# A change to a kernel

A Trainium2 kernel in Tile for eight cores. Each change is traced through the code before it is run; then its result is given, and at the end why.

## The inputs

From the reference program:

~~~python
kernel_name = 'mk_macaron_d1_jaxref_r8_bceeae'
_drawn_inputs = setup_float32
def setup_float32(seed: int=0):
    np.random.seed(seed)
    _w = jnp.asarray
    def _L0_attn_setup():
        import jax, jax.numpy as jnp
        import numpy as np
        B, S, E, H = (2, 256, 128, 16)
        D = E // H
        key = jax.random.key(0)
        ks = jax.random.split(key, 5)
        return {'hidden_states': jax.random.normal(ks[0], (B, S, E), dtype=jnp.float32), 'c_attn_w': jax.random.normal(ks[1], (E, 3 * E), dtype=jnp.float32) * 0.02, 'c_attn_b': jax.random.normal(ks[2], (3 * E,), dtype=jnp.float32) * 0.02, 'c_proj_w': jax.random.normal(ks[3], (E, E), dtype=jnp.float32) * 0.02, 'c_proj_b': jax.random.normal(ks[4], (E,), dtype=jnp.float32) * 0.02}
    _L0_attn_in = _L0_attn_setup()
    def _L0_ffn_setup():
        import jax, jax.numpy as jnp
        import numpy as np
        H, I, E_ROUTED, TOP_K = (128, 352, 7, 2)
        B, S = (4, 256)
        def _expert(h, g, u, d):
            return jnp.einsum('...i,hi->...h', jax.nn.silu(h @ g.T) * (h @ u.T), d)
        key = jax.random.key(0)
        ks = jax.random.split(key, 10)
        sc = 0.02
        return {'x': jax.random.normal(ks[0], (B, S, H), dtype=jnp.float32), 'sg': jax.random.normal(ks[1], (I, H), dtype=jnp.float32) * sc, 'su': jax.random.normal(ks[2], (I, H), dtype=jnp.float32) * sc, 'sd': jax.random.normal(ks[3], (H, I), dtype=jnp.float32) * sc, 'rg': jax.random.normal(ks[4], (E_ROUTED, I, H), dtype=jnp.float32) * sc, 'ru': jax.random.normal(ks[5], (E_ROUTED, I, H), dtype=jnp.float32) * sc, 'rd': jax.random.normal(ks[6], (E_ROUTED, H, I), dtype=jnp.float32) * sc, 'wr': jax.random.normal(ks[7], (E_ROUTED, H), dtype=jnp.float32) * sc, 'rb': jnp.zeros((E_ROUTED,), dtype=jnp.float32)}
    _L0_ffn_in = _L0_ffn_setup()
    _d = {'L0_attn_hidden_states': _L0_attn_in['hidden_states'], 'L0_attn_c_attn_w': _L0_attn_in['c_attn_w'], 'L0_attn_c_attn_b': _L0_attn_in['c_attn_b'], 'L0_attn_c_proj_w': _L0_attn_in['c_proj_w'], 'L0_attn_c_proj_b': _L0_attn_in['c_proj_b'], 'L0_ffn_sg': _L0_ffn_in['sg'], 'L0_ffn_su': _L0_ffn_in['su'], 'L0_ffn_sd': _L0_ffn_in['sd'], 'L0_ffn_rg': _L0_ffn_in['rg'], 'L0_ffn_ru': _L0_ffn_in['ru'], 'L0_ffn_rd': _L0_ffn_in['rd'], 'L0_ffn_wr': _L0_ffn_in['wr'], 'L0_ffn_rb': _L0_ffn_in['rb']}
    _x0 = _d['L0_attn_hidden_states']
    _d['L0_attn_hidden_states'] = jax.random.normal(jax.random.fold_in(jax.random.key(0), 1), (2, 1024, 128), dtype=_x0.dtype)
    del _x0
    return _d
def setup_float32(seed=0):
    import zlib
    import numpy as np
    out = dict(_drawn_inputs(seed))
    spreads = {'L0_ffn_rb': (0.0, 0.8)}
    factors = {'L0_attn_c_attn_w': 8.0,
     'L0_attn_c_attn_b': 8.0,
     'L0_attn_c_proj_w': 8.0,
     'L0_attn_c_proj_b': 2.77,
     'L0_ffn_sg': 5.527,
     'L0_ffn_su': 5.253,
     'L0_ffn_sd': 5.278,
     'L0_ffn_rg': 8.0,
     'L0_ffn_ru': 8.0,
     'L0_ffn_rd': 8.0,
     'L0_ffn_wr': 8.0}
    for name, (base, spread) in spreads.items():
        noise = np.random.default_rng([zlib.crc32(name.encode()), seed]).standard_normal(out[name].shape)
        drawn = base * np.exp(spread * noise) if base else spread * noise
        out[name] = jnp.asarray(drawn.astype(out[name].dtype))
    for name, factor in factors.items():
        out[name] = (out[name] * factor).astype(out[name].dtype)
    return out
def setup_inputs():
    return {k: jnp.asarray(v).astype(jnp.bfloat16) for k, v in setup_float32(0).items()}
~~~

## The kernel

This version passes the check below.

~~~python
import ml_dtypes
import numpy as np
import concourse.bass as bass
from concourse import mybir
BF = mybir.dt.bfloat16
F32 = mybir.dt.float32
HF = mybir.dt.float16
AF = mybir.ActivationFunctionType
ALU = mybir.AluOpType
AX = mybir.AxisListType
ET = mybir.EngineType
E = 128
NH = 16
D = 8
I = 352
NC11 = 11
TOK = 256
EPS = 1e-5
SCALE = 1.0 / float(np.sqrt(np.float32(D)))
def input_shard_spec():
    return {"L0_attn_hidden_states": ("core_a", None, None)}
def _consts():
    p = np.arange(128)
    ident = np.eye(128, dtype=np.float32)
    slot = (p // 8) % 4
    headmask = (slot[:, None] == np.arange(4)[None, :]).astype(np.float32)
    ones_m = np.broadcast_to(
        (np.arange(4)[:, None] == slot[None, :]).astype(np.float32)[None], (128, 4, 128)
    ).reshape(128, 512)
    table = np.concatenate([ident, headmask, np.zeros((128, 4), np.float32), ones_m], axis=1)
    r, tk, pk = p // 32, (p // 16) % 2, p % 16
    kpos = 8 * pk + 2 * r + tk
    q = np.arange(32)
    masks = np.stack(
        [(8 * (q % 16) + 2 * c + q // 16)[None, :] >= kpos[:, None] for c in range(4)], axis=0
    ).astype(np.float32)
    return table.astype(ml_dtypes.bfloat16), masks.astype(ml_dtypes.bfloat16)
def kernel(tc, ins, outs):
    nc = tc.nc
    x_in = ins["L0_attn_hidden_states"]
    wqkv, bqkv = ins["L0_attn_c_attn_w"], ins["L0_attn_c_attn_b"]
    wpj, bpj = ins["L0_attn_c_proj_w"], ins["L0_attn_c_proj_b"]
    sg, su, sd = ins["L0_ffn_sg"], ins["L0_ffn_su"], ins["L0_ffn_sd"]
    rg, ru, rd = ins["L0_ffn_rg"], ins["L0_ffn_ru"], ins["L0_ffn_rd"]
    wr, rb = ins["L0_ffn_wr"], ins["L0_ffn_rb"]
    out = outs[0]
    table_np, masks_np = _consts()
    table_d = nc.inline_tensor(table_np, name="const_table")
    masks_d = nc.inline_tensor(masks_np, name="mask_table")
    with (
        tc.sbuf_pool(name="persist", bufs=1) as pp,
        tc.sbuf_pool(name="work", bufs=3) as wk,
        tc.psum_pool(name="psb", bufs=3) as pb,
        tc.psum_pool(name="psa", bufs=2) as pa,
    ):
        pid = nc.sync.partition_id()
        cq = nc.sync.snap(pid % 4)
        x_sb = pp.tile([128, 2, E], BF, name="x_sb")
        nc.sync.dma_start(
            out=x_sb[:],
            in_=x_in[:, :, :].rearrange("o (p c t) e -> p (o c) t e", t=2, p=128, c=4)[:, bass.ds(cq, 1), :, :]
            .rearrange("p o t e -> p (o t) e"),
        )
        table = pp.tile([128, 648], BF, name="table")
        nc.scalar.dma_start(out=table[:], in_=table_d[:, :])
        ident = table[:, 0:128]
        hmask_bf = table[:, 128:132]
        ones_m = table[:, 136:648].rearrange("p (i e) -> p i e", i=4)
        def load_gu(shared, routed, nm, eng):
            t = pp.tile([128, 2, NC11, E], BF, name=nm)
            eng.dma_start(out=t[0:32, 0], in_=shared[:, :].rearrange("(p c) h -> p c h", p=32))
            eng.dma_start(out=t[32:128, 0], in_=routed[0:3].rearrange("e (p c) h -> (e p) c h", p=32))
            eng.dma_start(out=t[:, 1], in_=routed[3:7].rearrange("e (p c) h -> (e p) c h", p=32))
            return t
        wr_sb = pp.tile([8, E], BF, name="wr_sb")
        nc.scalar.dma_start(out=wr_sb[0:7, :], in_=wr[:, :])
        rb_bc = pp.tile([128, 8], BF, name="rb_bc")
        nc.scalar.dma_start(out=rb_bc[:, 1:8], in_=rb[:].unsqueeze(0).broadcast_to([128, 7]))
        g_nat = load_gu(sg, rg, "g_nat", nc.sync)
        u_nat = load_gu(su, ru, "u_nat", nc.scalar)
        d_nat = pp.tile([128, 8, I], BF, name="d_nat")
        nc.sync.dma_start(out=d_nat[:, 0], in_=sd[:, :])
        nc.sync.dma_start(out=d_nat[:, 1:8], in_=rd[:, :, :].rearrange("e h i -> h e i"))
        mask01 = pp.tile([128, 32], BF, name="mask01")
        nc.sync.dma_start(
            out=mask01[:], in_=masks_d[bass.ds(cq, 1), :, :].rearrange("o p j -> (o p) j")
        )
        wqkv_sb = pp.tile([128, 384], BF, name="wqkv_sb")
        nc.scalar.dma_start(out=wqkv_sb[:], in_=wqkv[:, :])
        wp_sb = pp.tile([128, 128], BF, name="wp_sb")
        nc.scalar.dma_start(out=wp_sb[:], in_=wpj[:, :])
        bq_sb = pp.tile([128, 3], BF, name="bq_sb")
        nc.scalar.dma_start(out=bq_sb[:], in_=bqkv[:].rearrange("(s p) -> p s", s=3), allow_slow_non_contiguous=True)
        pbias = pp.tile([128, 128], BF, name="pbias")
        nc.scalar.dma_start(out=pbias[:], in_=bpj[:].unsqueeze(0).broadcast_to([128, 128]))
        mask8 = pp.tile([128, 8, 16], BF, name="mask8")
        for j in range(4):
            nc.gpsimd.tensor_copy(mask8[:, 2 * j : 2 * j + 2, :], mask01[:].rearrange("p (t q) -> p t q", t=2))
        ident_h = pp.tile([128, 128], HF, name="ident_h")
        nc.vector.tensor_copy(ident_h[:], ident)
        ident_f = pp.tile([128, 128], F32, name="ident_f")
        nc.vector.tensor_copy(ident_f[:], ident)
        hmask = pp.tile([128, 4], F32, name="hmask")
        nc.vector.tensor_copy(hmask[:], hmask_bf)
        mhalf = pp.tile([128, 2], F32, name="mhalf")
        nc.gpsimd.memset(mhalf[:], -0.5)
        iota_i = pp.tile([128, 8], mybir.dt.int32, name="iota_i")
        nc.gpsimd.iota(iota_i[:], pattern=[[1, 8]], base=0, channel_multiplier=0)
        iota_f = pp.tile([128, 8], F32, name="iota_f")
        nc.vector.tensor_copy(iota_f[:], iota_i[:])
        vm = pp.tile([128, 8, 4, 128], HF, name="vm")
        nc.gpsimd.memset(vm[:], 0.0)
        gT = pp.tile([128, 22, 128], BF, name="gT")
        uT = pp.tile([128, 22, 128], BF, name="uT")
        dT = pp.tile([128, 22, 128], BF, name="dT")
        evac_n = [0]
        def evac(dst, src):
            evac_n[0] += 1
            if evac_n[0] % 2:
                nc.vector.tensor_copy(dst, src)
            else:
                nc.scalar.copy(dst, src)
        def wtrans(dst, srcf, lo, hi):
            ps = pb.tile([128, 2048], BF, name="ps_w", tag="big")
            for k in range(lo, hi):
                cols = slice((k - lo) * 128, (k - lo + 1) * 128)
                if srcf is None:
                    for e in range(4):
                        src = d_nat[:, 4 * (k // 11) + e, :].rearrange("h (p c) -> h p c", c=11)[:, :, k % 11]
                        nc.tensor.transpose(
                            ps[32 * e : 32 * e + 32, cols], src, ident, tile_position=(0, 32 * e)
                        )
                else:
                    nc.tensor.transpose(ps[:, cols], srcf(k), ident)
            evac(dst[:, lo:hi, :], ps[:, 0 : (hi - lo) * 128].rearrange("p (k e) -> p k e", e=128))
        def gsrc(k):
            return g_nat[:, k // 11, k % 11, :]
        def usrc(k):
            return u_nat[:, k // 11, k % 11, :]
        def layernorm(xt, dt_out, nm):
            st = wk.tile([128, 2, 6], F32, name=nm + "_st", tag="ln_st")
            mv = wk.tile([128, 2, 2], F32, name=nm + "_mv", tag="ln_mv")
            for t in range(2):
                nc.vector.bn_stats(st[:, t, :], xt[:, t, :])
                nc.vector.bn_aggr(mv[:, t, :], st[:, t, :])
            ve = wk.tile([128, 2], F32, name=nm + "_ve", tag="ln_ve")
            nc.vector.tensor_scalar(ve[:], mv[:, :, 1], EPS, None, ALU.add)
            rs = wk.tile([128, 2], F32, name=nm + "_rs", tag="ln_rs")
            nc.gpsimd.tensor_tensor(rs[:], ve[:], mhalf[:], ALU.pow)
            xn = wk.tile([128, 2, E], dt_out, name=nm + "_xn", tag="ln_xn" + str(dt_out))
            for t in range(2):
                nc.vector.tensor_scalar(
                    xn[:, t, :], xt[:, t, :], mv[:, t, 0:1], rs[:, t : t + 1], ALU.subtract, ALU.mult
                )
            return xn
        wrT = pp.tile([128, 8], F32, name="wrT")
        def prep_wr():
            ps = pb.tile([128, 2048], BF, name="ps_wr", tag="big")
            nc.tensor.transpose(ps[:, 0:7], wr_sb[0:7, :], ident[0:7, 0:7])
            nc.vector.tensor_copy(wrT[:, 0:7], ps[:, 0:7])
        def ffn(xres, nm, out_dt):
            xn = layernorm(xres, F32, nm)
            psx = pb.tile([128, 1024], F32, name=nm + "_psx", tag="big")
            for t in range(2):
                nc.tensor.transpose(psx[:, t * 128 : (t + 1) * 128], xn[:, t, :], ident_f[:])
            xnT_b = wk.tile([128, TOK], HF, name=nm + "_xnTb", tag="xnTb")
            xnT_f = wk.tile([128, TOK], F32, name=nm + "_xnTf", tag="xnTf")
            nc.vector.tensor_copy(xnT_b[:], psx[:, 0:TOK])
            nc.scalar.copy(xnT_f[:], psx[:, 0:TOK])
            psr = pb.tile([128, 1024], F32, name=nm + "_psr", tag="big")
            for t in range(2):
                nc.tensor.matmul(
                    psr[:, t * 8 : t * 8 + 7], xnT_f[:, t * 128 : (t + 1) * 128], wrT[:, 0:7], start=True, stop=True
                )
            lg = wk.tile([128, 2, 8], F32, name=nm + "_lg", tag="lg")
            nc.gpsimd.memset(lg[:, :, 0:1], -3.0e38)
            nc.vector.tensor_tensor(
                lg[:, :, 1:8],
                psr[:, 0:16].rearrange("p (t e) -> p t e", t=2)[:, :, 0:7],
                rb_bc[:, 1:8].unsqueeze(1).broadcast_to([128, 2, 7]),
                ALU.add,
            )
            m8 = wk.tile([128, 2, 8], F32, name=nm + "_m8", tag="m8")
            ix = wk.tile([128, 2, 8], mybir.dt.uint32, name=nm + "_ix", tag="ix")
            for t in range(2):
                nc.vector.max(m8[:, t, :], lg[:, t, :])
                nc.vector.max_index(ix[:, t, :], m8[:, t, :], lg[:, t, :])
            ixf = wk.tile([128, 2, 2], F32, name=nm + "_ixf", tag="ixf")
            nc.vector.tensor_copy(ixf[:], ix[:, :, 0:2])
            dlt = wk.tile([128, 2], F32, name=nm + "_dl", tag="dlt")
            nc.vector.tensor_tensor(dlt[:], m8[:, :, 0], m8[:, :, 1], ALU.subtract)
            th = wk.tile([128, 2], F32, name=nm + "_th", tag="th")
            nc.scalar.activation(th[:], dlt[:], AF.Tanh, scale=0.5)
            wh = wk.tile([128, 2, 2], F32, name=nm + "_wh", tag="wh")
            nc.vector.tensor_scalar(wh[:, 0, :], th[:], 0.25, 0.25, ALU.mult, ALU.add)
            nc.vector.tensor_scalar(wh[:, 1, :], th[:], -0.25, 0.25, ALU.mult, ALU.add)
            w1 = wk.tile([128, 2, 8], F32, name=nm + "_w1", tag="w1")
            w2 = wk.tile([128, 2, 8], F32, name=nm + "_w2", tag="w2")
            wt = wk.tile([128, 2, 8, 32], HF, name=nm + "_wt", tag="wt")
            for t in range(2):
                nc.vector.tensor_scalar(
                    w1[:, t, :], iota_f[:], ixf[:, t, 0:1], wh[:, 0, t : t + 1], ALU.is_equal, ALU.mult
                )
                nc.vector.tensor_scalar(
                    w2[:, t, :], iota_f[:], ixf[:, t, 1:2], wh[:, 1, t : t + 1], ALU.is_equal, ALU.mult
                )
            nc.vector.memset(w1[:, :, 0:1], 0.5)
            for t in range(2):
                nc.vector.tensor_tensor(
                    wt[:, t],
                    w1[:, t, :].unsqueeze(2).broadcast_to([128, 8, 32]),
                    w2[:, t, :].unsqueeze(2).broadcast_to([128, 8, 32]),
                    ALU.add,
                )
            psw = pb.tile([128, 1024], F32, name=nm + "_psw", tag="big")
            for ab in range(2):
                for t in range(2):
                    nc.tensor.matmul(
                        psw[:, ab * 256 + t * 128 : ab * 256 + (t + 1) * 128],
                        wt[:, t, 4 * ab : 4 * ab + 4, :].rearrange("p e q -> p (e q)"),
                        ident_h[:],
                        start=True,
                        stop=True,
                    )
            wb = wk.tile([128, 2, TOK], HF, name=nm + "_wb", tag="wb")
            nc.vector.tensor_copy(wb[:], psw[:, 0:512].rearrange("p (a t) -> p a t", a=2))
            y = [pa.tile([128, 512], F32, name=nm + f"_y{t}", tag="acc") for t in range(2)]
            for pr in range(11):
                ks = (2 * pr, 2 * pr + 1)
                ps = pb.tile([128, 1024], F32, name=nm + "_gu", tag="big")
                for n, k in enumerate(ks):
                    nc.tensor.matmul(ps[:, n * 256 : (n + 1) * 256], gT[:, k, :], xnT_b[:], start=True, stop=True)
                for n, k in enumerate(ks):
                    nc.tensor.matmul(
                        ps[:, 512 + n * 256 : 512 + (n + 1) * 256], uT[:, k, :], xnT_b[:], start=True, stop=True
                    )
                s = wk.tile([128, 2, TOK], HF, name=nm + "_s", tag="ffn_s")
                nc.scalar.activation(s[:], ps[:, 0:512].rearrange("p (n t) -> p n t", n=2), AF.Silu)
                if pr == 5:
                    wv = wb[:]
                else:
                    wv = wb[:, ks[0] // 11, :].unsqueeze(1).broadcast_to([128, 2, TOK])
                sw = wk.tile([128, 2, TOK], HF, name=nm + "_sw", tag="ffn_sw")
                (nc.gpsimd if pr % 3 == 1 else nc.vector).tensor_tensor(sw[:], s[:], wv, ALU.mult)
                h = wk.tile([128, 2, TOK], HF, name=nm + "_h", tag="ffn_h")
                nc.vector.tensor_tensor(h[:], sw[:], ps[:, 512:1024].rearrange("p (n t) -> p n t", n=2), ALU.mult)
                for n, k in enumerate(ks):
                    for t in range(2):
                        nc.tensor.matmul(
                            y[t][:, 0:128],
                            h[:, n, t * 128 : (t + 1) * 128],
                            dT[:, k, :],
                            start=(k == 0),
                            stop=(k == 21),
                        )
            xo = wk.tile([128, 2, E], out_dt, name=nm + "_xo", tag="xo" + str(out_dt))
            for t in range(2):
                nc.vector.tensor_tensor(xo[:, t, :], y[t][:, 0:128], xres[:, t, :], ALU.add)
            return xo
        prep_wr()
        for lo, hi in ((0, 11), (11, 22)):
            wtrans(gT, gsrc, lo, hi)
            wtrans(uT, usrc, lo, hi)
            wtrans(dT, None, lo, hi)
        psq = pb.tile([128, 2048], BF, name="psq", tag="big")
        nc.tensor.transpose(psq[:, 0:128], wqkv_sb[:, 0:128], ident)
        nc.tensor.transpose(psq[:, 128:256], wqkv_sb[:, 128:256], ident)
        wqkT = pp.tile([128, 2, 128], BF, name="wqkT")
        nc.vector.tensor_copy(wqkT[:], psq[:, 0:256].rearrange("p (s e) -> p s e", s=2))
        psq2 = pb.tile([128, 1024], F32, name="psq2", tag="big")
        nc.tensor.matmul(psq2[:, 0:128], wqkT[:, 0, :], wqkT[:, 1, :], start=True, stop=True)
        nc.tensor.matmul(psq2[:, 128:129], wqkT[:, 1, :], bq_sb[:, 0:1], start=True, stop=True)
        wqk = pp.tile([128, 2, 128], BF, name="wqk")
        nc.vector.tensor_copy(wqk[:, 0], psq2[:, 0:128])
        nc.vector.tensor_tensor(wqk[:, 1], psq2[:, 0:128], wqk[:, 0], ALU.subtract)
        bqk = pp.tile([128, 1], F32, name="bqk")
        nc.vector.tensor_tensor(bqk[:], psq2[:, 128:129], bq_sb[:, 1:2], ALU.add)
        psv = pb.tile([128, 1024], F32, name="psv", tag="big")
        nc.tensor.matmul(psv[:, 0:128], bq_sb[:, 2:3].broadcast_to([128, 128]), wp_sb[:], start=True, stop=True)
        bias_o = pp.tile([128, 128], F32, name="bias_o")
        nc.vector.tensor_tensor(bias_o[:], psv[:, 0:128], pbias[:], ALU.add)
        x1 = ffn(x_sb, "f1", F32)
        xn2 = layernorm(x1, HF, "ln2")
        psT = pb.tile([128, 2048], HF, name="psT", tag="big")
        for t in range(2):
            nc.tensor.transpose(psT[:, t * 128 : (t + 1) * 128], xn2[:, t, :], ident_h[:])
        mineT = pp.tile([128, TOK], HF, name="mineT")
        nc.vector.tensor_copy(mineT[:], psT[:, 0:TOK])
        every = pp.tile([128, 8, TOK], HF, name="every")
        with tc.collective(replica_groups=[list(range(8))], shared_outs=[every[:]], sems=1) as cc:
            (recv,) = cc.sems
            inc = cc.remote_dma_broadcast_einops(every[:], mineT[:], remote_sem=recv, repeat="R p f -> S p R f")
            cc.wait_inc(recv, inc, acquire=[every[:]])
        x1b = pp.tile([128, 2, E], F32, name="x1b")
        nc.gpsimd.tensor_tensor(x1b[:], x1[:], bias_o[:].unsqueeze(1).broadcast_to([128, 2, E]), ALU.add)
        psQ = pb.tile([128, 1024], F32, name="psQ", tag="big")
        for z in range(2):
            nc.tensor.matmul(psQ[:, 0:TOK], wqk[:, z, :], mineT[:], start=(z == 0), stop=(z == 1))
        qm = pp.tile([128, 4, TOK], HF, name="qm")
        for i in range(4):
            nc.vector.tensor_scalar(qm[:, i, :], psQ[:, 0:TOK], bqk[:], hmask[:, i : i + 1], ALU.add, ALU.mult)
        bsel = nc.vector.snap(nc.vector.partition_id() // 4)
        kT = pp.tile([128, 8, 8, 16], HF, name="kT")
        nc.vector.tensor_copy(
            kT[:].rearrange("p b r j -> p r b j"),
            every[:, bass.ds(bsel * 4, 4), :].rearrange("p r (t b j) -> p (r t) b j", t=2, b=8),
        )
        def kblk(b, rows=slice(0, 128)):
            return kT[rows, b].rearrange("p r j -> p (r j)")
        psV = pb.tile([128, 1024], F32, name="psV", tag="big")
        for b in range(8):
            nc.tensor.matmul(
                psV[:, b * 128 : (b + 1) * 128], kblk(b), wqkv_sb[:, 256:384], start=True, stop=True
            )
        for i in range(4):
            dst = vm[:].rearrange("p b i (g s d) -> p i s b g d", g=4, s=4)[:, i, i]
            src = psV[:].rearrange("p (b g s d) -> p s b g d", b=8, g=4, s=4)[:, i]
            if i % 2:
                nc.scalar.copy(dst, src)
            else:
                nc.vector.tensor_copy(dst, src)
        attn = pa.tile([128, 512], F32, name="attn", tag="acc")
        sums = pa.tile([128, 512], F32, name="sums", tag="acc")
        banks = [
            [(0, 0), (0, 1)],
            [(0, 2), (0, 3)],
            [(1, 0), (1, 1)],
            [(1, 2), (1, 3)],
            [(2, 0), (2, 1)],
            [(2, 2), (2, 3)],
            [(3, 0), (3, 1), (6, 0), (6, 1)],
            [(3, 2), (3, 3), (6, 2), (6, 3)],
            [(4, 0), (4, 1), (4, 2), (4, 3)],
            [(5, 0), (5, 1), (5, 2), (5, 3), (7, 0), (7, 1), (7, 2), (7, 3)],
        ]
        units = [(bk, gp) for bk in banks for gp in ((0, 1), (2, 3))]
        pts = {}
        def qk(u):
            bk, gp = units[u]
            ps = pb.tile([128, 1024], F32, name="ps_s", tag="big")
            off = 0
            for kb, i in bk:
                w = 256 - 32 * kb
                for n, g in enumerate(gp):
                    nc.tensor.matmul(
                        ps[:, n * 512 + off : n * 512 + off + w],
                        kblk(kb, slice(32 * g, 32 * g + 32)),
                        qm[32 * g : 32 * g + 32, i, :].rearrange("p (t q) -> p t q", t=2)[:, :, 16 * kb : 128],
                        start=True,
                        stop=True,
                    )
                off += w
            pt = wk.tile([128, 2, 512], BF, name="pt", tag="pt", bufs=6)
            nc.scalar.activation(
                pt[:, :, 0:off],
                ps[:].rearrange("p (n w) -> p n w", n=2)[:, :, 0:off],
                AF.Exp,
                scale=SCALE,
            )
            off = 0
            for kb in sorted({kb for kb, _ in bk}):
                m = sum(1 for kk, _ in bk if kk == kb)
                w = 128 - 16 * kb
                strip = pt[:, :, off : off + 2 * m * w].rearrange("p n (j q) -> p n j q", j=2 * m)[:, :, :, 0:16]
                nc.vector.tensor_tensor(
                    strip,
                    strip,
                    mask8[:, 0 : 2 * m, :].unsqueeze(1).broadcast_to([128, 2, 2 * m, 16]),
                    ALU.mult,
                )
                off += 2 * m * w
            pts[u] = pt
        seen = set()
        def pv(u):
            bk = units[u][0]
            off = 0
            for j, (kb, i) in enumerate(bk):
                w = 256 - 32 * kb
                first = u == 0 and j == 0
                last = u == len(units) - 2 and j == len(bk) - 1
                for acc, wgt in ((attn, vm[:, kb, i]), (sums, ones_m[:, i])):
                    for g in range(4):
                        rows = slice(32 * g, 32 * g + 32)
                        nc.tensor.matmul(
                            acc[rows, 0:256].rearrange("p (t q) -> p t q", t=2)[:, :, 16 * kb : 128],
                            wgt[:, rows],
                            pts[u + g // 2][:, g % 2, off : off + w],
                            start=first,
                            stop=last,
                            tile_position=(0, 32 * g),
                        )
                off += w
        with tc.manual_schedule(engines={ET.PE}):
            nu = len(units)
            for u in range(3):
                qk(u)
            for u in range(0, nu, 2):
                for v in (u + 3, u + 4):
                    if v < nu:
                        qk(v)
                pv(u)
        rsum = pp.tile([128, TOK], F32, name="rsum")
        nc.vector.reciprocal(rsum[:], sums[:, 0:TOK])
        attnT = pp.tile([128, TOK], HF, name="attnT")
        nc.vector.tensor_tensor(attnT[:], attn[:, 0:TOK], rsum[:], ALU.mult)
        psO = pb.tile([128, 1024], F32, name="psO", tag="big")
        for t in range(2):
            nc.tensor.matmul(
                psO[:, t * 128 : (t + 1) * 128], attnT[:, t * 128 : (t + 1) * 128], wp_sb[:], start=True, stop=True
            )
        x2 = pp.tile([128, 2, E], F32, name="x2")
        nc.vector.tensor_tensor(x2[:], psO[:, 0:TOK].rearrange("p (t e) -> p t e", t=2), x1b[:], ALU.add)
        x3 = ffn(x2, "f2", BF)
        fin = pp.tile([128, 8, 2 * E], BF, name="fin")
        with tc.collective(replica_groups=[list(range(8))], shared_outs=[fin[:]], sems=1) as cc:
            (recv,) = cc.sems
            inc = cc.remote_dma_broadcast_einops(
                fin[:], x3[:].rearrange("p t e -> p (t e)"), remote_sem=recv, repeat="R p f -> S p R f"
            )
            cc.wait_inc(recv, inc, acquire=[fin[:]])
        ov = out[:, :, :].rearrange("b (p c t) e -> p b (c t e)", t=2, p=128, c=4)
        for b, eng in ((0, nc.sync), (1, nc.scalar)):
            eng.dma_start(out=ov[:, b], in_=fin[:, 4 * b : 4 * b + 4, :].rearrange("p r f -> p (r f)"))
~~~

## The check

Each version is built for the chip and then run in the instruction-level simulator with its race detector on. The run must end, and the outputs must be finite and agree with the reference within bounds. A version can fail by a data race, a semaphore race, a deadlock, NaN or inf, wrong values, a read of memory that it has not written, or a refusal by the build. The simulator fills memory that was never written with NaN and refuses most reads of bytes that still belong to an earlier tile. Tile gives a tile its slot at its first write; tiles of one tag take their slots in the order in which the code first writes them, while other ready work may be reordered; a deadlock over slots is found when the kernel is built.

## Change 1, to the kernel above

~~~diff
--- before.py
+++ after.py
@@ -137,16 +137,19 @@
             return g_nat[:, k // 11, k % 11, :]
         def usrc(k):
             return u_nat[:, k // 11, k % 11, :]
-        def layernorm(xt, dt_out, nm):
+        def ln_stats(xt, nm):
             st = wk.tile([128, 2, 6], F32, name=nm + "_st", tag="ln_st")
             mv = wk.tile([128, 2, 2], F32, name=nm + "_mv", tag="ln_mv")
             for t in range(2):
                 nc.vector.bn_stats(st[:, t, :], xt[:, t, :])
                 nc.vector.bn_aggr(mv[:, t, :], st[:, t, :])
+            rs = wk.tile([128, 2], F32, name=nm + "_rs", tag="ln_rs")
             ve = wk.tile([128, 2], F32, name=nm + "_ve", tag="ln_ve")
             nc.vector.tensor_scalar(ve[:], mv[:, :, 1], EPS, None, ALU.add)
-            rs = wk.tile([128, 2], F32, name=nm + "_rs", tag="ln_rs")
             nc.gpsimd.tensor_tensor(rs[:], ve[:], mhalf[:], ALU.pow)
+            return mv, rs
+        def ln_apply(xt, stats, dt_out, nm):
+            mv, rs = stats
             xn = wk.tile([128, 2, E], dt_out, name=nm + "_xn", tag="ln_xn" + str(dt_out))
             for t in range(2):
                 nc.vector.tensor_scalar(
@@ -158,129 +161,192 @@
             ps = pb.tile([128, 2048], BF, name="ps_wr", tag="big")
             nc.tensor.transpose(ps[:, 0:7], wr_sb[0:7, :], ident[0:7, 0:7])
             nc.vector.tensor_copy(wrT[:, 0:7], ps[:, 0:7])
-        def ffn(xres, nm, out_dt):
-            xn = layernorm(xres, F32, nm)
-            psx = pb.tile([128, 1024], F32, name=nm + "_psx", tag="big")
-            for t in range(2):
-                nc.tensor.transpose(psx[:, t * 128 : (t + 1) * 128], xn[:, t, :], ident_f[:])
+        lg = pp.tile([128, 2, 8], F32, name="lg")
+        nc.gpsimd.memset(lg[:, :, 0:1], -3.0e38)
+        w16 = pp.tile([128, 2, 8], HF, name="w16")
+        nc.gpsimd.memset(w16[:, :, 0:1], 0.5)
+        FU = [list(range(0, 4)), list(range(4, 8)), list(range(8, 11)),
+              list(range(11, 15)), list(range(15, 19)), list(range(19, 22))]
+        def ffn(xres, nm, out_dt, hooks):
+            def hook(key):
+                for fn in hooks.get(key, ()):
+                    fn()
+            stats = ln_stats(xres, nm)
+            xn_h = ln_apply(xres, stats, HF, nm + "h")
+            xn_f = ln_apply(xres, stats, F32, nm + "f")
             xnT_b = wk.tile([128, TOK], HF, name=nm + "_xnTb", tag="xnTb")
             xnT_f = wk.tile([128, TOK], F32, name=nm + "_xnTf", tag="xnTf")
-            nc.vector.tensor_copy(xnT_b[:], psx[:, 0:TOK])
-            nc.scalar.copy(xnT_f[:], psx[:, 0:TOK])
-            psr = pb.tile([128, 1024], F32, name=nm + "_psr", tag="big")
-            for t in range(2):
-                nc.tensor.matmul(
-                    psr[:, t * 8 : t * 8 + 7], xnT_f[:, t * 128 : (t + 1) * 128], wrT[:, 0:7], start=True, stop=True
-                )
-            lg = wk.tile([128, 2, 8], F32, name=nm + "_lg", tag="lg")
-            nc.gpsimd.memset(lg[:, :, 0:1], -3.0e38)
-            nc.vector.tensor_tensor(
-                lg[:, :, 1:8],
-                psr[:, 0:16].rearrange("p (t e) -> p t e", t=2)[:, :, 0:7],
-                rb_bc[:, 1:8].unsqueeze(1).broadcast_to([128, 2, 7]),
-                ALU.add,
-            )
-            m8 = wk.tile([128, 2, 8], F32, name=nm + "_m8", tag="m8")
-            ix = wk.tile([128, 2, 8], mybir.dt.uint32, name=nm + "_ix", tag="ix")
-            for t in range(2):
-                nc.vector.max(m8[:, t, :], lg[:, t, :])
-                nc.vector.max_index(ix[:, t, :], m8[:, t, :], lg[:, t, :])
-            ixf = wk.tile([128, 2, 2], F32, name=nm + "_ixf", tag="ixf")
-            nc.vector.tensor_copy(ixf[:], ix[:, :, 0:2])
-            dlt = wk.tile([128, 2], F32, name=nm + "_dl", tag="dlt")
-            nc.vector.tensor_tensor(dlt[:], m8[:, :, 0], m8[:, :, 1], ALU.subtract)
-            th = wk.tile([128, 2], F32, name=nm + "_th", tag="th")
-            nc.scalar.activation(th[:], dlt[:], AF.Tanh, scale=0.5)
-            wh = wk.tile([128, 2, 2], F32, name=nm + "_wh", tag="wh")
-            nc.vector.tensor_scalar(wh[:, 0, :], th[:], 0.25, 0.25, ALU.mult, ALU.add)
-            nc.vector.tensor_scalar(wh[:, 1, :], th[:], -0.25, 0.25, ALU.mult, ALU.add)
-            w1 = wk.tile([128, 2, 8], F32, name=nm + "_w1", tag="w1")
-            w2 = wk.tile([128, 2, 8], F32, name=nm + "_w2", tag="w2")
-            wt = wk.tile([128, 2, 8, 32], HF, name=nm + "_wt", tag="wt")
-            for t in range(2):
-                nc.vector.tensor_scalar(
-                    w1[:, t, :], iota_f[:], ixf[:, t, 0:1], wh[:, 0, t : t + 1], ALU.is_equal, ALU.mult
-                )
-                nc.vector.tensor_scalar(
-                    w2[:, t, :], iota_f[:], ixf[:, t, 1:2], wh[:, 1, t : t + 1], ALU.is_equal, ALU.mult
-                )
-            nc.vector.memset(w1[:, :, 0:1], 0.5)
-            for t in range(2):
+            wb = wk.tile([128, 2, TOK], HF, name=nm + "_wb", tag="wb")
+            S, U, SW, H = {}, {}, {}, {}
+            def trans_h():
+                px = pa.tile([128, 1024], HF, name=nm + "_pxh", tag="acc")
+                for t in range(2):
+                    nc.tensor.transpose(px[:, t * 128 : (t + 1) * 128], xn_h[:, t, :], ident_h[:])
+                nc.vector.tensor_copy(xnT_b[:], px[:, 0:TOK])
+            def trans_f():
+                px = pa.tile([128, 512], F32, name=nm + "_pxf", tag="acc")
+                for t in range(2):
+                    nc.tensor.transpose(px[:, t * 128 : (t + 1) * 128], xn_f[:, t, :], ident_f[:])
+                nc.scalar.copy(xnT_f[:], px[:, 0:TOK])
+            def router():
+                psr = pa.tile([128, 512], F32, name=nm + "_psr", tag="acc")
+                for t in range(2):
+                    nc.tensor.matmul(
+                        psr[:, t * 8 : t * 8 + 7], xnT_f[:, t * 128 : (t + 1) * 128], wrT[:, 0:7],
+                        start=True, stop=True,
+                    )
                 nc.vector.tensor_tensor(
-                    wt[:, t],
-                    w1[:, t, :].unsqueeze(2).broadcast_to([128, 8, 32]),
-                    w2[:, t, :].unsqueeze(2).broadcast_to([128, 8, 32]),
+                    lg[:, :, 1:8],
+                    psr[:, 0:16].rearrange("p (t e) -> p t e", t=2)[:, :, 0:7],
+                    rb_bc[:, 1:8].unsqueeze(1).broadcast_to([128, 2, 7]),
                     ALU.add,
                 )
-            psw = pb.tile([128, 1024], F32, name=nm + "_psw", tag="big")
-            for ab in range(2):
-                for t in range(2):
-                    nc.tensor.matmul(
-                        psw[:, ab * 256 + t * 128 : ab * 256 + (t + 1) * 128],
-                        wt[:, t, 4 * ab : 4 * ab + 4, :].rearrange("p e q -> p (e q)"),
-                        ident_h[:],
-                        start=True,
-                        stop=True,
-                    )
-            wb = wk.tile([128, 2, TOK], HF, name=nm + "_wb", tag="wb")
-            nc.vector.tensor_copy(wb[:], psw[:, 0:512].rearrange("p (a t) -> p a t", a=2))
-            y = [pa.tile([128, 512], F32, name=nm + f"_y{t}", tag="acc") for t in range(2)]
-            for pr in range(11):
-                ks = (2 * pr, 2 * pr + 1)
-                ps = pb.tile([128, 1024], F32, name=nm + "_gu", tag="big")
-                for n, k in enumerate(ks):
-                    nc.tensor.matmul(ps[:, n * 256 : (n + 1) * 256], gT[:, k, :], xnT_b[:], start=True, stop=True)
-                for n, k in enumerate(ks):
-                    nc.tensor.matmul(
-                        ps[:, 512 + n * 256 : 512 + (n + 1) * 256], uT[:, k, :], xnT_b[:], start=True, stop=True
-                    )
-                s = wk.tile([128, 2, TOK], HF, name=nm + "_s", tag="ffn_s")
-                nc.scalar.activation(s[:], ps[:, 0:512].rearrange("p (n t) -> p n t", n=2), AF.Silu)
-                if pr == 5:
-                    wv = wb[:]
-                else:
-                    wv = wb[:, ks[0] // 11, :].unsqueeze(1).broadcast_to([128, 2, TOK])
-                sw = wk.tile([128, 2, TOK], HF, name=nm + "_sw", tag="ffn_sw")
-                (nc.gpsimd if pr % 3 == 1 else nc.vector).tensor_tensor(sw[:], s[:], wv, ALU.mult)
-                h = wk.tile([128, 2, TOK], HF, name=nm + "_h", tag="ffn_h")
-                nc.vector.tensor_tensor(h[:], sw[:], ps[:, 512:1024].rearrange("p (n t) -> p n t", n=2), ALU.mult)
-                for n, k in enumerate(ks):
+                m8 = wk.tile([128, 2, 8], F32, name=nm + "_m8", tag="m8")
+                ix = wk.tile([128, 2, 8], mybir.dt.uint32, name=nm + "_ix", tag="ix")
+                for t in range(2):
+                    nc.vector.max(m8[:, t, :], lg[:, t, :])
+                dlt = wk.tile([128, 2], F32, name=nm + "_dl", tag="dlt")
+                nc.vector.tensor_tensor(dlt[:], m8[:, :, 0], m8[:, :, 1], ALU.subtract)
+                th = wk.tile([128, 2], F32, name=nm + "_th", tag="th")
+                nc.scalar.activation(th[:], dlt[:], AF.Tanh, scale=0.5)
+                for t in range(2):
+                    nc.vector.max_index(ix[:, t, :], m8[:, t, :], lg[:, t, :])
+                ixf = wk.tile([128, 2, 2], F32, name=nm + "_ixf", tag="ixf")
+                nc.vector.tensor_copy(ixf[:], ix[:, :, 0:2])
+                wh = wk.tile([128, 2, 2], F32, name=nm + "_wh", tag="wh")
+                nc.vector.tensor_scalar(wh[:, 0, :], th[:], 0.25, 0.25, ALU.mult, ALU.add)
+                nc.vector.tensor_scalar(wh[:, 1, :], th[:], -0.25, 0.25, ALU.mult, ALU.add)
+                w12 = wk.tile([128, 2, 2, 8], F32, name=nm + "_w12", tag="w12")
+                for t in range(2):
+                    for z in range(2):
+                        nc.vector.tensor_scalar(
+                            w12[:, z, t, :], iota_f[:], ixf[:, t, z : z + 1], wh[:, z, t : t + 1],
+                            ALU.is_equal, ALU.mult,
+                        )
+                nc.vector.tensor_tensor(w16[:, :, 1:8], w12[:, 0, :, 1:8], w12[:, 1, :, 1:8], ALU.add)
+                wt = wk.tile([128, 16, 32], HF, name=nm + "_wt", tag="wt")
+                nc.vector.tensor_copy(
+                    wt[:], w16[:].rearrange("p t e -> p (t e)").unsqueeze(2).broadcast_to([128, 16, 32])
+                )
+                return wt
+            def spread(wt):
+                psw = pa.tile([128, 512], F32, name=nm + "_psw", tag="acc")
+                for ab in range(2):
                     for t in range(2):
                         nc.tensor.matmul(
-                            y[t][:, 0:128],
-                            h[:, n, t * 128 : (t + 1) * 128],
-                            dT[:, k, :],
-                            start=(k == 0),
-                            stop=(k == 21),
+                            psw[:, ab * 256 + t * 128 : ab * 256 + (t + 1) * 128],
+                            wt[:, 8 * t + 4 * ab : 8 * t + 4 * ab + 4, :].rearrange("p e q -> p (e q)"),
+                            ident_h[:], start=True, stop=True,
                         )
+                nc.scalar.copy(wb[:], psw[:, 0:512].rearrange("p (a t) -> p a t", a=2))
+            def v3(t, n):
+                return t[:, 0 : n * TOK].rearrange("p (n t) -> p n t", n=n)
+            def wview(u, n):
+                return wb[:, FU[u][0] // 11, :].unsqueeze(1).broadcast_to([128, n, TOK])
+            def G(u):
+                n = len(FU[u])
+                ps = pb.tile([128, 1024], F32, name=nm + "_g", tag="big")
+                for j, k in enumerate(FU[u]):
+                    nc.tensor.matmul(ps[:, j * TOK : (j + 1) * TOK], gT[:, k, :], xnT_b[:], start=True, stop=True)
+                S[u] = wk.tile([128, 4, TOK], HF, name=nm + "_s", tag="ffn_s")
+                nc.scalar.activation(S[u][:, 0:n], v3(ps, n), AF.Silu)
+            def UP(u):
+                n = len(FU[u])
+                ps = pb.tile([128, 1024], F32, name=nm + "_u", tag="big")
+                for j, k in enumerate(FU[u]):
+                    nc.tensor.matmul(ps[:, j * TOK : (j + 1) * TOK], uT[:, k, :], xnT_b[:], start=True, stop=True)
+                H[u] = wk.tile([128, 4, TOK], HF, name=nm + "_h", tag="ffn_h", bufs=4)
+                T = wk.tile([128, 4, TOK], HF, name=nm + "_hw", tag="ffn_hw", bufs=4)
+                eng = nc.gpsimd if u in (1, 3, 5) else nc.vector
+                if u < 3:
+                    nc.vector.tensor_tensor(T[:, 0:n], S[u][:, 0:n], v3(ps, n), ALU.mult)
+                    SW[u] = lambda: eng.tensor_tensor(H[u][:, 0:n], T[:, 0:n], wview(u, n), ALU.mult)
+                else:
+                    eng.tensor_tensor(T[:, 0:n], S[u][:, 0:n], wview(u, n), ALU.mult)
+                    nc.vector.tensor_tensor(H[u][:, 0:n], T[:, 0:n], v3(ps, n), ALU.mult)
+            ybox = []
+            def Y(u):
+                if not ybox:
+                    ybox.append(pa.tile([128, 512], F32, name=nm + "_y", tag="acc"))
+                y = ybox[0]
+                for j, k in enumerate(FU[u]):
+                    for t in range(2):
+                        nc.tensor.matmul(
+                            y[:, t * 128 : (t + 1) * 128], H[u][:, j, t * 128 : (t + 1) * 128], dT[:, k, :],
+                            start=(k == 0 and t == 0), stop=(k == 21 and t == 1),
+                        )
+            with tc.manual_schedule(engines={ET.PE}):
+                hook("start")
+                trans_h()
+                hook("xn")
+                G(0)
+                trans_f()
+                hook("g0")
+                G(1)
+                wt = router()
+                UP(0)
+                hook("u0")
+                G(2)
+                UP(1)
+                spread(wt)
+                SW[0]()
+                SW[1]()
+                hook("u1")
+                G(3)
+                UP(2)
+                SW[2]()
+                Y(0)
+                hook("y0")
+                G(4)
+                UP(3)
+                Y(1)
+                hook("y1")
+                G(5)
+                UP(4)
+                Y(2)
+                UP(5)
+                Y(3)
+                Y(4)
+                Y(5)
             xo = wk.tile([128, 2, E], out_dt, name=nm + "_xo", tag="xo" + str(out_dt))
-            for t in range(2):
-                nc.vector.tensor_tensor(xo[:, t, :], y[t][:, 0:128], xres[:, t, :], ALU.add)
+            nc.vector.tensor_tensor(
+                xo[:], ybox[0][:, 0:256].rearrange("p (t e) -> p t e", t=2), xres[:], ALU.add
+            )
             return xo
-        prep_wr()
-        for lo, hi in ((0, 11), (11, 22)):
-            wtrans(gT, gsrc, lo, hi)
-            wtrans(uT, usrc, lo, hi)
-            wtrans(dT, None, lo, hi)
-        psq = pb.tile([128, 2048], BF, name="psq", tag="big")
-        nc.tensor.transpose(psq[:, 0:128], wqkv_sb[:, 0:128], ident)
-        nc.tensor.transpose(psq[:, 128:256], wqkv_sb[:, 128:256], ident)
-        wqkT = pp.tile([128, 2, 128], BF, name="wqkT")
-        nc.vector.tensor_copy(wqkT[:], psq[:, 0:256].rearrange("p (s e) -> p s e", s=2))
-        psq2 = pb.tile([128, 1024], F32, name="psq2", tag="big")
-        nc.tensor.matmul(psq2[:, 0:128], wqkT[:, 0, :], wqkT[:, 1, :], start=True, stop=True)
-        nc.tensor.matmul(psq2[:, 128:129], wqkT[:, 1, :], bq_sb[:, 0:1], start=True, stop=True)
-        wqk = pp.tile([128, 2, 128], BF, name="wqk")
-        nc.vector.tensor_copy(wqk[:, 0], psq2[:, 0:128])
-        nc.vector.tensor_tensor(wqk[:, 1], psq2[:, 0:128], wqk[:, 0], ALU.subtract)
-        bqk = pp.tile([128, 1], F32, name="bqk")
-        nc.vector.tensor_tensor(bqk[:], psq2[:, 128:129], bq_sb[:, 1:2], ALU.add)
-        psv = pb.tile([128, 1024], F32, name="psv", tag="big")
-        nc.tensor.matmul(psv[:, 0:128], bq_sb[:, 2:3].broadcast_to([128, 128]), wp_sb[:], start=True, stop=True)
-        bias_o = pp.tile([128, 128], F32, name="bias_o")
-        nc.vector.tensor_tensor(bias_o[:], psv[:, 0:128], pbias[:], ALU.add)
-        x1 = ffn(x_sb, "f1", F32)
-        xn2 = layernorm(x1, HF, "ln2")
+        def attn_weights():
+            psq = pb.tile([128, 2048], BF, name="psq", tag="big")
+            nc.tensor.transpose(psq[:, 0:128], wqkv_sb[:, 0:128], ident)
+            nc.tensor.transpose(psq[:, 128:256], wqkv_sb[:, 128:256], ident)
+            wqkT = pp.tile([128, 2, 128], BF, name="wqkT")
+            nc.vector.tensor_copy(wqkT[:], psq[:, 0:256].rearrange("p (s e) -> p s e", s=2))
+            psq2 = pb.tile([128, 1024], F32, name="psq2", tag="big")
+            nc.tensor.matmul(psq2[:, 0:128], wqkT[:, 0, :], wqkT[:, 1, :], start=True, stop=True)
+            nc.tensor.matmul(psq2[:, 128:129], wqkT[:, 1, :], bq_sb[:, 0:1], start=True, stop=True)
+            wqk = pp.tile([128, 2, 128], BF, name="wqk")
+            nc.vector.tensor_copy(wqk[:, 0], psq2[:, 0:128])
+            nc.vector.tensor_tensor(wqk[:, 1], psq2[:, 0:128], wqk[:, 0], ALU.subtract)
+            bqk = pp.tile([128, 1], F32, name="bqk")
+            nc.vector.tensor_tensor(bqk[:], psq2[:, 128:129], bq_sb[:, 1:2], ALU.add)
+            psv = pb.tile([128, 1024], F32, name="psv", tag="big")
+            nc.tensor.matmul(psv[:, 0:128], bq_sb[:, 2:3].broadcast_to([128, 128]), wp_sb[:], start=True, stop=True)
+            bias_o = pp.tile([128, 128], F32, name="bias_o")
+            nc.vector.tensor_tensor(bias_o[:], psv[:, 0:128], pbias[:], ALU.add)
+            return wqk, bqk, bias_o
+        box = []
+        hooks = {
+            "start": [prep_wr, lambda: wtrans(gT, gsrc, 0, 11)],
+            "xn": [lambda: wtrans(uT, usrc, 0, 11)],
+            "g0": [],
+            "u0": [lambda: wtrans(gT, gsrc, 11, 22)],
+            "u1": [lambda: wtrans(dT, None, 0, 11)],
+            "y0": [lambda: wtrans(uT, usrc, 11, 22)],
+            "y1": [lambda: wtrans(dT, None, 11, 22), lambda: box.append(attn_weights())],
+        }
+        x1 = ffn(x_sb, "f1", F32, hooks)
+        wqk, bqk, bias_o = box[0]
+        dummy = pp.tile([128, 2], F32, name="dummy")
+        nc.scalar.activation(dummy[:, 0:1], x1[:, 0, 0:1], AF.Exp, scale=0.0)
+        xn2 = ln_apply(x1, ln_stats(x1, "ln2"), HF, "ln2")
         psT = pb.tile([128, 2048], HF, name="psT", tag="big")
         for t in range(2):
             nc.tensor.transpose(psT[:, t * 128 : (t + 1) * 128], xn2[:, t, :], ident_h[:])
@@ -399,6 +465,7 @@
                     if v < nu:
                         qk(v)
                 pv(u)
+        nc.scalar.activation(dummy[:, 1:2], pts[len(units) - 1][:, 0, 0:1], AF.Silu, scale=0.0)
         rsum = pp.tile([128, TOK], F32, name="rsum")
         nc.vector.reciprocal(rsum[:], sums[:, 0:TOK])
         attnT = pp.tile([128, TOK], HF, name="attnT")
@@ -410,7 +477,7 @@
             )
         x2 = pp.tile([128, 2, E], F32, name="x2")
         nc.vector.tensor_tensor(x2[:], psO[:, 0:TOK].rearrange("p (t e) -> p t e", t=2), x1b[:], ALU.add)
-        x3 = ffn(x2, "f2", BF)
+        x3 = ffn(x2, "f2", BF, {})
         fin = pp.tile([128, 8, 2 * E], BF, name="fin")
         with tc.collective(replica_groups=[list(range(8))], shared_outs=[fin[:]], sems=1) as cc:
             (recv,) = cc.sems
~~~

### Trace

1. The diff, in order.
   - `layernorm` splits into `ln_stats` (tags `ln_st`, `ln_mv`, `ln_ve`, `ln_rs`) and `ln_apply`; the `rs` tile() call moves up.
   - `lg` and `w16` become persistent, with column 0 preset on Pool.
   - `ffn` is rewritten as PE-ordered pieces: transposes, router, spread and `y` share tag `acc` (2 slots); `G`/`UP` use `big` (3 slots, two banks each) over six units `FU`; `ffn_s` has 3 slots, `ffn_h` and `ffn_hw` 4 each.
   - `y` shrinks from two banks to one.
   - Weight transposes and `attn_weights` move into hooks of the first ffn.
   - Two `dummy` activations are added; `f2` gets `{}`.

2. `ln_stats`. A slot is taken at first write, so moving the `rs` call changes nothing. `mv` and `rs` are allocated three times (f1, ln2, f2) in 3 slots, and both `ln_apply` calls read the same pair. Closed.

3. Are `lg` and `w16` whole before they are read? `lg[:, :, 0:1]` is set to -3.0e38 and `lg[:, :, 1:8]` is written by the router before `max`. The second ffn rewrites only 1:8. `w16[:, :, 0:1]` is 0.5 and 1:8 is the sum of the two `w12` planes. Index 0 can never win against -3.0e38, so dropping its column from `w12` loses nothing. Every byte has a writer.

4. Index layout of the spread. `w16` flattens to 8t+e, so `wt[:, 8*t+4*ab : +4, :]` holds experts 4ab..4ab+3 of token half t; flattening (e q) gives 128 stationary columns, row 32·(e-4ab)+q. This is the old layout. The four outputs fill 512 fp32, one bank, each a single `start=True` matmul. ScalarE then copies to `wb`, as that engine may read PSUM.

5. Units. `FU` = 0–3, 4–7, 8–10, 11–14, 15–18, 19–21: 22 chunks without overlap. `FU[u][0] // 11` is 0,0,0,1,1,1, and no unit crosses 11, so one `wb` plane serves each. In `G(0)` outputs land at columns 0, 256, 512, 768: each stays inside one 512-column bank. For n=3 only 768 columns are written and `v3(ps, 3)` reads just those; `S[u][:, 0:n]` and H at j<n agree.

6. Weight order.
   - gT 0–10 is made in "start", before `G(0)`; gT 11–21 in "u0", before `G(3)`.
   - uT 0–10 comes in "xn", before `UP(0)`; uT 11–21 in "y0", before `UP(3)`.
   - dT 0–10 comes in "u1", before `Y(0)`; dT 11–21 in "y1", before `Y(3)`.
   - `wrT` comes from `prep_wr` in "start", ahead of `router()`.
   - The second ffn reads the persistent tiles. `wqk, bqk, bias_o` come from `box[0]`, filled in "y1".

   All precede their readers.

7. Does `SW[u] = lambda:` bind late to a wrong unit? `eng`, `T`, `n`, `u` are locals of that `UP` call, so each closure keeps its own. `SW[0]` and `SW[1]` run after `spread`, `SW[2]` after `UP(2)`, hence each H is written before `Y(u)`. For u≥3, `wview` is read in `UP`, and `UP(3)` follows `spread`.

8. Engine legality. Pool units 1, 3, 5: for u=1 the VectorE instruction takes `v3(ps, n)` and Pool runs `H = T * wb`; for u=3 and 5 Pool runs `T = S * wb` and VectorE takes the PSUM operand. Pool therefore touches only SBUF; the Trainium skill says GpSimd cannot access PSUM. VectorE products have at most one PSUM input each. The `xn_h` transpose is fp16 into an fp16 tile, with `ident_h`; `xn_f` is fp32 into fp32. An fp16 [128,1024] tile is 2048 B, exactly a bank.

9. Slots of `acc`: pxh s0, pxf s1, psr s0, psw s1, y s0. psr needs the `xnT_b` copy; psw needs the `xnT_f` copy; y needs the logits add. Each releasing instruction depends only on PE work already issued. Then attn takes s1 after the `wb` copy, sums s0 after `xo`, and f2's pxh and pxf follow the `attnT` product and the reciprocal. No cycle.

10. Slots of `big` under the fixed PE order: prep_wr 0, gT 1, uT 2, G0 0, G1 1, U0 2, gT 0, G2 1, U1 2, dT 0, G3 1, U2 2, uT 0, G4 1, U3 2, dT 0, psq 1, psq2 2, psv 0, G5 1, U4 2, U5 0. U0, U1 and U2 are freed by T products that need no `wb`, so nothing holds PE before `spread`. U3 is freed by H[3], which needs `wb`, already produced. psq2 needs the `wqkT` copy of psq, which needs only psq.

11. SBUF rings. S[3] reuses S[0], read in `UP(0)`; S[5] reuses S[2], read in `UP(2)`, earlier. T[4] reuses T[0], consumed by `SW[0]`. H[4] reuses H[0], freed by `Y(0)`, earlier in PE order than `UP(4)`; H[5] waits on `Y(1)`. f2 H[0] gets the slot of f1 H[2], freed by `Y(2)`. The rings grow by roughly 13 KB against persistent tiles of some tens of KB, far from 208 KiB.

12. The riskiest line: both halves of `y` share one bank, with `start=(k == 0 and t == 0)`. Does t=1 lose or gain data? k=0, t=0 clears the bits of the whole bank over all four quadrants, then sets columns 0–127. k=0, t=1 has no start; columns 128–255 have clear bits, so it overwrites. At k=5 both halves add; at k=21 likewise. The Trainium skill names this idiom: start only on the first matmul in the bank, with disjoint columns. No other group uses the bank until `xo` has read it. `stop` on only the last matmul has no observable effect on hardware, by the same skill. The old stale contents of psr are overwritten.

13. The dummies. `dummy[:, 0:1]` reads `x1` with scale 0, giving exp(0)=1; column 1 reads `pts[19][:, 0, 0:1]`, written by its Exp and masked strip; it is the last `pt`, so its slot is not reused. Both are finite and never read.

14. Values. T now holds silu·up in fp16 for u<3, later scaled; weights near 0.16 over 128 inputs keep this far below fp16's range. `xn` is rounded to fp16 before the transpose instead of after it: the same rounding. The router keeps its fp32 path.

15. Forecast: a pass is expected. The riskiest new access is the shared `y` bank, closed by `start=(k == 0 and t == 0)` with disjoint columns. The remaining doubt is a builder ordering effect of the long PE-scheduled region.

Verdict before the run: it passes the check (chance of passing: 88 in 100).

### Result

The version passed the check.

## Why change 1 passed

A near version read memory that it had not written, or went out of bounds:

~~~text
concourse.bass_interp.WorkerFailure: Worker process crashed during simulation: 1 (exit code 1), 2 (exit code 1), 3 (exit code 1), 4 (exit code 1), 5 (exit code 1), 6 (exit code 1), 7 (exit code 1), 8 (exit code 1)
Worker 1 raised RuntimeError: Attempt to read data for sbuf tensor f1_wb_182 (id: 40) accessed memory that's uninitialized
(The other workers' errors are in this exception's `raised`, and on stderr.)
~~~

From that version to this one:

~~~diff
--- before.py
+++ after.py
@@ -261,5 +261,5 @@
                 if u < 3:
                     nc.vector.tensor_tensor(T[:, 0:n], S[u][:, 0:n], v3(ps, n), ALU.mult)
-                    eng.tensor_tensor(H[u][:, 0:n], T[:, 0:n], wview(u, n), ALU.mult)
+                    SW[u] = lambda: eng.tensor_tensor(H[u][:, 0:n], T[:, 0:n], wview(u, n), ALU.mult)
                 else:
                     eng.tensor_tensor(T[:, 0:n], S[u][:, 0:n], wview(u, n), ALU.mult)
@@ -274,5 +274,5 @@
                         nc.tensor.matmul(
                             y[:, t * 128 : (t + 1) * 128], H[u][:, j, t * 128 : (t + 1) * 128], dT[:, k, :],
-                            start=(k == 0), stop=(k == 21),
+                            start=(k == 0 and t == 0), stop=(k == 21 and t == 1),
                         )
             with tc.manual_schedule(engines={ET.PE}):
@@ -290,7 +290,10 @@
                 UP(1)
                 spread(wt)
+                SW[0]()
+                SW[1]()
                 hook("u1")
                 G(3)
                 UP(2)
+                SW[2]()
                 Y(0)
                 hook("y0")
~~~

The place that could most easily have broken is `wb`. `UP(0)` and `UP(1)` stand before `spread(wt)`, and `spread` holds the only write: `nc.scalar.copy(wb[:], ...)`. In this version `UP(u)` for u<3 forms only `T = S * up`. The product with `wb` is stored as `SW[u] = lambda: eng.tensor_tensor(H[u][:, 0:n], T[:, 0:n], wview(u, n), ALU.mult)`, and `SW[0]()`, `SW[1]()` are called after `spread(wt)`, `SW[2]()` after `UP(2)`. So every read of `wb` is written in the code after its write, and `H[0]` is filled before `Y(0)`. Units 3 to 5 read `wb` inside `UP`, which is later still.

The near version ran the same multiply inside `UP`, so `UP(0)` read `f1_wb` before any write to it in the code. Its message names that tensor: "f1_wb_182 ... accessed memory that's uninitialized". It names no instruction; the read in `UP(0)` is likely the first.

The rule, from the code and the message: dependencies follow the order in which the code writes the accesses, so a read written ahead of the only write has no earlier write to wait for.

On a chip. No chip run of this version is shown, and a pass in the simulator leaves that open.

The trace in hindsight. The forecast was right. Step 7 decided it: "`SW[0]` and `SW[1]` run after `spread`", together with the closures keeping their own `u`, `n`, `T` and `eng`. Step 10 adds that the first three `T` products need no `wb`. The recounts agree: the 22 chunks, the `acc` and `big` slot sequences, 20 units ending at `pts[19]`, and ring growth of 9 KiB to 22 KiB, which is 13. Step 15 ranked the shared `y` bank as the riskiest access; the run that failed points to `wb` instead. The near version also had `start=(k == 0)` on both halves of `y`: by step 12's rule the start at t=1 clears the bits of the t=0 half, so the k=1 matmul would overwrite that half's k=0 product. Its message reports only `wb`, so the failed run does not test that second repair. The pass settles in the simulator the builder ordering doubt of step 15.

To carry over. When a kernel's pieces become functions called in a hand-written order, list for each tile the call that first writes it and check that every call reading it, deferred lambdas included, comes later.
